# A change to a kernel

A Trainium2 kernel in Tile. Each change is traced through the code before it is run; then its result is given, and at the end why.

## The inputs

From the reference program:

~~~python
kernel_name = 'mk_perceiver_d1_seqx_r4_c046d2'
~~~

The reference program's inputs, by name, type and shape:

~~~text
x: float32 [128, 32, 512]
ctx_2048: float32 [128, 257, 512]
mask_BxSx4224_bf0: bool [128, 32, 1056]
L0_xattn_wq: float32 [512, 512]
L0_xattn_wk: float32 [512, 512]
L0_xattn_wv: float32 [512, 512]
L0_xattn_wo: float32 [512, 512]
L0_attn_attn_norm_w: float32 [512]
L0_attn_Wq: float32 [512, 512]
L0_attn_Wk: float32 [512, 512]
L0_attn_Wv: float32 [512, 512]
L0_attn_conv_q: float32 [512, 4]
L0_attn_conv_k: float32 [512, 4]
L0_attn_conv_v: float32 [512, 4]
L0_attn_Wbeta: float32 [32, 512]
L0_attn_out_norm_w: float32 [512]
L0_attn_Wout: float32 [512, 512]
L0_attn_mlp_norm_w: float32 [512]
L0_attn_Wgate: float32 [1408, 512]
L0_attn_Wup: float32 [1408, 512]
L0_attn_Wdown: float32 [512, 1408]
L0_ffn_w_gate: float32 [2048, 512]
L0_ffn_w_up: float32 [2048, 512]
L0_ffn_w_down: float32 [512, 2048]
~~~

## The kernel

This version passes the check below.

~~~python
import math
from contextlib import ExitStack
import concourse.bass as bass
import concourse.tile as tile
from concourse import mybir
from concourse.masks import make_identity
from concourse._compat import with_exitstack
FP = mybir.dt.float32
BF = mybir.dt.bfloat16
AF = mybir.ActivationFunctionType
ALU = mybir.AluOpType
AX = mybir.AxisListType
PSUM = bass.MemoryType.PSUM
DRAM = bass.MemoryType.DRAM
P = 128
D = 512
DC = D // P
NB = 128
T = 32
NT = NB * T
LC = 257
NK = LC + T
H = 32
HD = 16
TAPS = 4
FF = 1408
FC = FF // P
IF = 2048
IC = IF // P
LN_EPS = 1e-5
RMS_EPS = 1e-6
Q_EPS = 1e-5
MAGIC = 12582912.0
def bc(ap, n):
    return ap.unsqueeze(len(ap.shape)).to_broadcast([*ap.shape, n])
def pools(tc, *specs):
    stack = ExitStack()
    got = []
    for name, bufs, *space in specs:
        kw = {"space": space[0]} if space else {}
        got.append(stack.enter_context(tc.tile_pool(name=name, bufs=bufs, reuse_waits="tile", **kw)))
    return stack, got
class Ctx:
    def __init__(self, ctx, tc):
        self.tc, self.nc = tc, tc.nc
        nc = self.nc
        const = ctx.enter_context(tc.tile_pool(name="const", bufs=1))
        self.ident = const.tile([P, P], FP, name="ident")
        make_identity(nc, self.ident)
        self.identb = const.tile([P, P], BF, name="identb")
        nc.vector.tensor_copy(self.identb, self.ident)
        self.ones = const.tile([P, P], FP, name="ones")
        nc.vector.memset(self.ones, 1.0)
        self.ln_eps = const.tile([P, 1], FP, name="ln_eps")
        nc.vector.memset(self.ln_eps, LN_EPS)
        self.rms_eps = const.tile([P, 1], FP, name="rms_eps")
        nc.vector.memset(self.rms_eps, RMS_EPS)
    def mean_var(self, pool, x, mv):
        st = pool.tile([P, 6], FP, name="bn_st")
        self.nc.vector.bn_stats(st, x)
        self.nc.vector.bn_aggr(mv, st)
    def transposed(self, ps, x, ident, dtype=FP):
        rows, n = x.shape[0], x.shape[1] // P
        pt = ps.tile([P, n, rows], dtype, name="ps")
        for c in range(n):
            self.nc.tensor.transpose(pt[:, c, :], x[:, c * P : (c + 1) * P], ident[:rows, :rows])
        return pt
def load_rows(nc, dst, src):
    nc.sync.dma_start(dst, src.rearrange("(c p) n -> p c n", p=P))
def mixed(*steps):
    lists = [[0.0, total, s] for total, s in steps if s is not None]
    while lists:
        one = min(lists, key=lambda a: a[0] / a[1])
        cost = next(one[2], None)
        if cost is None:
            lists.remove(one)
        else:
            one[0] += cost
def part(steps, cost):
    done = 0.0
    while done < cost:
        c = next(steps, None)
        if c is None:
            return
        done += c
        yield c
def quantised_weights(g: Ctx, pool, st, ps, out, weights):
    nc = g.nc
    for (src, dst), sc in zip(weights, out):
        k, m = src.shape
        rows = src.rearrange("(c p) n -> p c n", p=P)
        pieces = [rows[:, c, n : n + D] for c in range(k // P) for n in range(0, m, D)]
        def load(piece):
            t = pool.tile([P, D], FP, name="raw", bufs=3)
            nc.sync.dma_start(t, piece)
            return t
        sums = st.tile([P, len(pieces)], FP, name="sums", bufs=1)
        for i, piece in enumerate(pieces):
            nc.vector.tensor_reduce(
                sums[:, i : i + 1], load(piece), AX.X, ALU.add, apply_absolute_value=True
            )
            yield
        tot = st.tile([P, 1], FP, name="tot", bufs=1)
        nc.vector.tensor_reduce(tot, sums, AX.X, ALU.add)
        pt = ps.tile([P, 1], FP, name="ps")
        nc.tensor.matmul(pt, g.ones, tot, start=True, stop=True)
        nc.vector.tensor_scalar(sc, pt, 1.0 / (k * m), Q_EPS, ALU.mult, ALU.max)
        inv = st.tile([P, 1], FP, name="inv", bufs=1)
        nc.vector.reciprocal(inv, sc)
        nc.vector.tensor_scalar_mul(sc, sc, 1.0 / 127.0)
        for i, piece in enumerate(pieces):
            t = load(piece)
            q = pool.tile([P, D], BF, name="qw")
            nc.vector.tensor_scalar(t, t, inv, 1.0, ALU.mult, ALU.min)
            nc.vector.tensor_scalar(t, t, -1.0, MAGIC, ALU.max, ALU.add)
            nc.vector.tensor_scalar(q, t, MAGIC, None, ALU.subtract)
            nc.gpsimd.dma_start(dst[:, i * D : (i + 1) * D], q)
            yield
def cross_attention(g: Ctx, x, ctx_kv, wqT, wkT, wvT, woT, x1, scales, ffn_weights):
    tc, nc = g.tc, g.nc
    SG = 512
    scale = 1.0 / math.sqrt(D)
    stack, (wp1, qp, wp2, sp, wp3, xp, cp, wk, st, ps) = pools(
        tc, ("a_w1", 1), ("a_q", 2), ("a_w2", 1), ("a_sg", 2), ("a_w3", 1), ("a_x", 8), ("a_ctx", 2),
        ("a_wk", 2), ("a_st", 4), ("a_ps", 8, PSUM),
    )
    with stack:
        def load_x(s):
            xt = []
            for i in range(SG // P):
                t = xp.tile([P, D], FP, name="xt")
                r = s * SG + i * P
                nc.sync.dma_start(t, x[r : r + P, :])
                xt.append(t)
            return xt
        def load_ctx(gi):
            b0 = gi * 4
            cx = cp.tile([P, 4, 2, D], FP, name="cx", bufs=3)
            nc.sync.dma_start(
                cx.rearrange("p b r d -> p b (r d)"),
                ctx_kv[b0 : b0 + 4, 0 : LC - 1, :].rearrange("b (p r) d -> p b (r d)", r=2),
            )
            cl = cp.tile([4, D], FP, name="cl")
            nc.sync.dma_start(cl, ctx_kv[b0 : b0 + 4, LC - 1, :])
            vx = cp.tile([T + 1, 4, D], FP, name="vx")
            nc.sync.dma_start(vx[T : T + 1], ctx_kv[b0 : b0 + 4, LC - 1, :].unsqueeze(0))
            return cx, cl, vx
        def keys(ctx_tiles, hT, kT, i):
            cx, cl, vx = ctx_tiles
            pv = ps.tile([P, D], FP, name="ps")
            for dc in range(DC):
                nc.tensor.matmul(
                    pv, hT[:, dc, i * P : (i + 1) * P], w["v"][:, dc, :],
                    start=dc == 0, stop=dc == DC - 1,
                )
            vn = wk.tile([P, D], FP, name="vn")
            nc.vector.tensor_copy(vn, pv)
            for j in range(4):
                nc.gpsimd.dma_start(vx[0:T, j, :], vn[j * T : (j + 1) * T, :])
            kall = cp.tile([P, DC, 4, NK], FP, name="kall", bufs=1)
            for j in range(4):
                for r in range(2):
                    pt = g.transposed(ps, cx[:, j, r, :], g.ident)
                    dst = kall[:, :, j, r * P : (r + 1) * P]
                    (nc.vector.tensor_copy if r else nc.scalar.copy)(dst, pt)
            pl = g.transposed(ps, cl, g.ident)
            nc.vector.tensor_copy(kall[:, :, :, NK - 1], pl)
            nc.gpsimd.tensor_copy(
                kall[:, :, :, 2 * P : 2 * P + T],
                kT[:, :, i * P : (i + 1) * P].rearrange("p c (b t) -> p c b t", b=4),
            )
            return kall
        def weights(kall, qT, i):
            sc = ps.tile([P, NK], FP, name="ps")
            for ec in range(DC):
                for j in range(4):
                    q0 = i * P + j * T
                    nc.tensor.matmul(
                        sc[j * T : (j + 1) * T, :], qT[:, ec, q0 : q0 + T], kall[:, ec, j, :],
                        start=ec == 0, stop=ec == DC - 1,
                    )
            nms = st.tile([P, 1], FP, name="nms")
            nc.vector.tensor_reduce(nms, sc, AX.X, ALU.max, negate=True)
            nc.vector.tensor_scalar_mul(nms, nms, scale)
            pr = wk.tile([P, NK], FP, name="pr")
            rs = st.tile([P, 1], FP, name="rs")
            nc.scalar.activation(pr, sc, AF.Exp, bias=nms, scale=scale, accum_out=rs)
            nc.vector.reciprocal(rs, rs)
            return pr, rs
        def turned(pr):
            pp = ps.tile([P, 3, P], FP, name="ps")
            for r in range(3):
                m = P if r < 2 else T + 1
                nc.tensor.transpose(pp[0:m, r, :], pr[:, r * P : r * P + m], g.ident)
            prT = wk.tile([P, 3, P], FP, name="prT")
            nc.scalar.copy(prT[:, 0:2, :], pp[:, 0:2, :])
            nc.vector.tensor_copy(prT[0 : T + 1, 2, :], pp[0 : T + 1, 2, :])
            return prT
        def values(cx, vx, prT, rinv):
            av = ps.tile([P, D], FP, name="ps")
            for r in range(3):
                for j in range(4):
                    js = slice(j * T, (j + 1) * T)
                    if r < 2:
                        lhsT, rhs = prT[:, r, js], cx[:, j, r, :]
                    else:
                        lhsT, rhs = prT[0 : T + 1, 2, js], vx[:, j, :]
                    nc.tensor.matmul(av[js, :], lhsT, rhs, start=r == 0, stop=r == 2)
            ao = wk.tile([P, D], FP, name="ao")
            nc.vector.tensor_scalar_mul(ao, av, rinv)
            return ao
        def flipped(ao):
            aoT = wk.tile([P, DC, P], FP, name="aoT")
            nc.scalar.copy(aoT, g.transposed(ps, ao, g.ident))
            return aoT
        def project(n, xt, aoT):
            po = ps.tile([P, D], FP, name="ps")
            for dc in range(DC):
                nc.tensor.matmul(
                    po, aoT[:, dc, :], w["o"][:, dc, :], start=dc == 0, stop=dc == DC - 1
                )
            xo = wk.tile([P, D], FP, name="xo")
            nc.vector.tensor_add(xo, po, xt)
            nc.gpsimd.dma_start(x1[n * P : (n + 1) * P, :], xo)
        xt = load_x(0)
        loaded, quantised = {0: load_ctx(0), 1: load_ctx(1)}, None
        soft, out = None, None
        w = {}
        for n, src, wp in (("q", wqT, wp1), ("k", wkT, wp1), ("v", wvT, wp2), ("o", woT, wp3)):
            w[n] = wp.tile([P, DC, D], FP, name=f"w{n}")
            load_rows(nc, w[n], src)
        for s in range(NT // SG):
            mv = st.tile([P, SG // P, 2], FP, name="mv")
            for i in range(SG // P):
                g.mean_var(st, xt[i], mv[:, i, :])
            rstd = st.tile([P, SG // P], FP, name="rstd")
            nc.scalar.activation(rstd, mv[:, :, 1], AF.Sqrt, bias=g.ln_eps)
            nc.vector.reciprocal(rstd, rstd)
            hT = sp.tile([P, DC, SG], FP, name="hT")
            for i in range(SG // P):
                xn = wk.tile([P, D], FP, name="xn")
                nc.vector.tensor_scalar(
                    xn, xt[i], mv[:, i, 0:1], rstd[:, i : i + 1], ALU.subtract, ALU.mult
                )
                nc.scalar.copy(hT[:, :, i * P : (i + 1) * P], g.transposed(ps, xn, g.ident))
            qT = sp.tile([P, DC, SG], FP, name="qT", bufs=1)
            kT = sp.tile([P, DC, SG], FP, name="kT", bufs=1)
            for wn, dst in ((w["q"], qT), (w["k"], kT)):
                for ec in range(DC):
                    pp = ps.tile([P, SG], FP, name="ps")
                    for dc in range(DC):
                        nc.tensor.matmul(
                            pp, wn[:, dc, ec * P : (ec + 1) * P], hT[:, dc, :],
                            start=dc == 0, stop=dc == DC - 1,
                        )
                    (nc.vector.tensor_copy if ec % 2 else nc.scalar.copy)(dst[:, ec, :], pp)
            if quantised is None:
                quantised = quantised_weights(g, qp, st, ps, scales, ffn_weights)
            xt_next = load_x(s + 1) if s + 1 < NT // SG else None
            for i in range(SG // P):
                n = s * (SG // P) + i
                kept = loaded.pop(n)
                kall = keys(kept, hT, kT, i)
                if soft is not None:
                    m, xm, (cx, _, vx), pr, rs = soft
                    prT = turned(pr)
                if out is not None:
                    project(*out)
                    out = None
                if soft is not None:
                    ao = values(cx, vx, prT, rs)
                if n + 2 < NT // P:
                    loaded[n + 2] = load_ctx(n + 2)
                for _ in range(2):
                    next(quantised, None)
                got = weights(kall, qT, i)
                if soft is not None:
                    out = m, xm, flipped(ao)
                for _ in range(2):
                    next(quantised, None)
                soft = n, xt[i], kept, *got
            xt = xt_next
        project(*out)
        m, xm, (cx, _, vx), pr, rs = soft
        project(m, xm, flipped(values(cx, vx, turned(pr), rs)))
SG = 512
NG = NT // SG
GT = SG // P
GB = SG // T
H4 = 4
NC8 = H // H4
HH = 8
TB = 256
NTL = TB // P
SOLVE = 82.0
def scaled_rows(nc, wp, name, norm, ws, engine=None):
    mul = engine.mul if engine else nc.vector.tensor_scalar_mul
    nw = wp.tile([P, DC], FP, name=name, bufs=1)
    nc.sync.dma_start(nw, norm.rearrange("(c p) -> p c", p=P))
    for t in ws:
        for dc in range(DC):
            mul(t[:, dc, :], t[:, dc, :], nw[:, dc : dc + 1])
class Substitution:
    def __init__(self, g, pool, ld, vd, ud):
        self.nc, self.pool, self.ld, self.vd, self.ud = g.nc, pool, ld, vd, ud
    def solve(self, gi):
        nc = self.nc
        L = self.pool.tile([P, T, H4, T + 1], FP, name="L")
        nc.sync.dma_start(
            L.rearrange("p s h t -> p (s h t)"),
            self.ld[gi].rearrange("c (b s) f -> (c b) (s f)", s=T),
        )
        W = self.pool.tile([P, T, H4, HD], FP, name="W", bufs=2)
        nc.sync.dma_start(
            W.rearrange("p t h v -> p (t h v)"),
            self.vd[gi].rearrange("c (b t) f -> (c b) (t f)", t=T),
        )
        for s in range(T):
            nc.vector.tensor_mul(W[:, s], W[:, s], bc(L[:, s, :, T], HD))
            n = T - 1 - s
            if n:
                pr = self.pool.tile([P, T - 1, H4, HD], FP, name="pr")
                nc.vector.tensor_mul(
                    pr[:, 0:n],
                    bc(L[:, s, :, s + 1 : T].rearrange("p h t -> p t h"), HD),
                    W[:, s].unsqueeze(1).to_broadcast([P, n, H4, HD]),
                )
                yield 0.3 + 0.07 * n
                nc.vector.tensor_sub(W[:, s + 1 :], W[:, s + 1 :], pr[:, 0:n])
            yield 0.1 + 0.07 * n
        nc.gpsimd.dma_start(
            self.ud[gi].rearrange("c (b t) f -> (c b) (t f)", t=T),
            W.rearrange("p t h v -> p (t h v)"),
        )
def delta_products(
    g: Ctx, x1, stats, norm_w, wqT, wkT, wvT, conv_q, conv_k, conv_v, wbT, heads, headsT, causal,
    ld, vd, pd, beside,
):
    tc, nc = g.tc, g.nc
    KT = 256
    stack, (xp, wp1, wk1, wp, st, wk, wp2, wk2, wp3, wk3, psp, psn, ps, psg) = pools(
        tc, ("b_x", 4), ("b_w1", 1), ("b_h", 2), ("b_w", 1), ("b_st", 4), ("b_k", 2), ("b_w2", 1),
        ("b_v", 1), ("b_m", 2), ("b_g", 3), ("b_pp", 3, PSUM), ("b_pn", 1, PSUM), ("b_ps", 2, PSUM),
        ("b_pg", 2, PSUM),
    )
    with stack:
        w, cw = {}, {}
        for n, src, p in (("k", wkT, wp1), ("q", wqT, wp1), ("v", wvT, wp2)):
            w[n] = p.tile([P, DC, D], FP, name=f"w{n}")
            load_rows(nc, w[n], src)
        w["b"] = wp.tile([P, DC, H], FP, name="wb")
        load_rows(nc, w["b"], wbT)
        for n, src in (("q", conv_q), ("k", conv_k), ("v", conv_v)):
            cw[n] = wp.tile([P, DC, TAPS], FP, name=f"cw{n}")
            nc.sync.dma_start(cw[n], src.rearrange("(c p) j -> p c j", p=P))
        hs = wp.tile([P, DC, H], FP, name="hs")
        nc.sync.dma_start(hs, heads.rearrange("(c p) h -> p c h", p=P))
        hsT = wp.tile([2 * H, DC, P], FP, name="hsT")
        for n in range(2):
            nc.sync.dma_start(hsT[n * H : (n + 1) * H], headsT.rearrange("h (c p) -> h c p", p=P))
        cm = wp.tile([P, T], FP, name="cm")
        nc.sync.dma_start(cm, causal)
        scaled_rows(nc, wp, "nw", norm_w, [w["k"], w["q"], w["v"], w["b"]])
        eps2 = wp.tile([P, 1], FP, name="eps2")
        nc.vector.memset(eps2, LN_EPS * RMS_EPS)
        tiny = wp.tile([P, 1], FP, name="tiny")
        nc.vector.memset(tiny, 1e-30)
        kqm = [wp3.tile([P, HH, 2, KT], FP, name=f"kqm{i}", bufs=1) for i in range(3)]
        for t in kqm:
            nc.gpsimd.memset(t, 0.0)
        turn = {"kqm": 0}
        def take(name, of):
            turn[name] += 1
            return of[turn[name] % len(of)]
        def load(gi):
            mv, _ = stats[gi]
            xt = []
            for i in range(GT):
                xt.append(xp.tile([P, D], FP, name="xt"))
                r0 = gi * SG + i * P
                nc.sync.dma_start(xt[i], x1[r0 : r0 + P, :])
                g.mean_var(st, xt[i], mv[:, i, :])
            return xt
        def factors(gi):
            mv, rs = stats[gi]
            nc.scalar.activation(rs[:, :, 0], mv[:, :, 1], AF.Sqrt, bias=g.ln_eps)
            nc.scalar.activation(
                rs[:, :, 1], mv[:, :, 1], AF.Sqrt, bias=eps2, scale=1.0 + RMS_EPS
            )
            nc.vector.reciprocal(rs, rs)
        def channels(hT, n, ec, dst):
            pp = psp.tile([P, GB, T], FP, name="pp")
            for dc in range(DC):
                nc.tensor.matmul(
                    pp.rearrange("p b t -> p (b t)"), w[n][:, dc, ec * P : (ec + 1) * P],
                    hT[:, dc, :], start=dc == 0, stop=dc == DC - 1,
                )
            acc = wk.tile([P, GB, T], FP, name="acc", bufs=3)
            nc.scalar.activation(acc, pp, AF.Copy, scale=cw[n][:, ec, TAPS - 1 : TAPS])
            for d in range(1, TAPS):
                nc.vector.scalar_tensor_tensor(
                    acc[:, :, d:], pp[:, :, : T - d], cw[n][:, ec, TAPS - 1 - d : TAPS - d],
                    acc[:, :, d:], ALU.mult, ALU.add,
                )
            nc.scalar.activation(acc, acc, AF.Silu)
            nc.scalar.activation(dst, acc.rearrange("p b t -> p (b t)"), AF.Silu)
        def lengths(kq, pn, ec):
            sq = wk.tile([P, 2, SG], FP, name="sq")
            nc.scalar.activation(sq, kq[:, ec], AF.Square)
            for n in range(2):
                nc.tensor.matmul(
                    pn[n * H : (n + 1) * H], hs[:, ec, :], sq[:, n],
                    start=ec == 0, stop=ec == DC - 1,
                )
        def store_v(gi, ec, v2):
            pv = ps.tile([P, GT, P], FP, name="ps")
            for i in range(GT):
                nc.tensor.transpose(pv[:, i, :], v2[:, i * P : (i + 1) * P], g.ident)
            vt = wk2.tile([P, GT, P], FP, name="vt", bufs=1)
            nc.scalar.copy(vt, pv)
            for c in range(2):
                nc.gpsimd.dma_start(
                    vd[gi, 2 * ec + c].rearrange("(i p) f -> p i f", p=P),
                    vt[:, :, c * P // 2 : (c + 1) * P // 2],
                )
        def unit(kq, rn, ec):
            for n in range(2):
                pr = ps.tile([P, SG], FP, name="ps")
                ns = slice(n * H, (n + 1) * H)
                nc.tensor.matmul(pr, hsT[ns, ec, :], rn[ns], start=True, stop=True)
                nc.vector.tensor_mul(kq[:, ec, n, :], kq[:, ec, n, :], pr)
        def masked(kq, ec, n):
            m = take("kqm", kqm)
            for h in range(HH):
                rows = slice(h * HD, (h + 1) * HD)
                nc.sync.dma_start(m[rows, h], kq[rows, ec, :, n * KT : (n + 1) * KT])
            return m
        def products(gi, kq, beta, ec, i, m):
            pg = psg.tile([P, HH, 2, T], FP, name="pg")
            for j in range(4):
                js = slice(j * T, (j + 1) * T)
                t0 = i * P + j * T
                nc.tensor.matmul(
                    pg[js], kq[:, ec, 0, t0 : t0 + T],
                    m[:, :, :, t0 % KT : t0 % KT + T], start=True, stop=True,
                )
            gk = wk3.tile([P, HH, T + 1], FP, name="gk")
            nc.scalar.copy(gk[:, :, 0:T], pg[:, :, 0, :])
            nc.gpsimd.tensor_copy(gk[:, :, T], beta[:, i, ec * HH : (ec + 1) * HH])
            nc.gpsimd.dma_start(
                ld[gi, 2 * ec : 2 * ec + 2, i * P : (i + 1) * P, :].rearrange("c r f -> r c f"),
                gk.rearrange("p (c h) t -> p c (h t)", c=2),
            )
            gq = wk3.tile([P, HH, T], FP, name="gq")
            nc.vector.tensor_mul(
                gq, pg[:, :, 1, :], cm.unsqueeze(1).to_broadcast([P, HH, T])
            )
            nc.gpsimd.dma_start(pd[gi, i, ec], gq.rearrange("p h t -> p (h t)"))
        pieces = [(ec, n) for ec in range(DC) for n in range(SG // KT)]
        per = KT // P
        todo = [(n, ec) for ec in range(DC) for n in "kq"] + [("v", ec) for ec in range(DC)]
        made, rows = {}, {}
        def a_round(gi):
            new, old = gi < NG, gi >= 1
            if old:
                kq0, rn0, beta0 = made.pop(gi - 1)
            held = []
            if new:
                mv, rs = stats[gi]
                xt = rows.pop(gi)
                hT = wk1.tile([P, DC, SG], FP, name="hT", bufs=1)
            for i in range(GT):
                if new:
                    hn = wk1.tile([P, D], FP, name="hn")
                    nc.vector.tensor_scalar(
                        hn, xt[i], mv[:, i, 0:1], rs[:, i, 1:2], ALU.subtract, ALU.mult
                    )
                    nc.scalar.copy(hT[:, :, i * P : (i + 1) * P], g.transposed(ps, hn, g.ident))
                if old:
                    unit(kq0, rn0, i)
                    while len(held) < len(kqm) and pieces[len(held)][0] <= i:
                        held.append(masked(kq0, *pieces[len(held)]))
                yield 3
            if new:
                beta = st.tile([P, GT, H], FP, name="beta", bufs=2)
                kq = wk3.tile([P, DC, 2, SG], FP, name="kq", bufs=2)
                pn = psn.tile([2 * H, SG], FP, name="pn")
                rn = wk.tile([2 * H, SG], FP, name="rn", bufs=1)
                made[gi] = kq, rn, beta
            v = {}
            done = 0
            for j, (n, ec) in enumerate(todo):
                if new:
                    if n == "v":
                        v[ec] = wk2.tile([P, SG], FP, name="v2", bufs=2)
                        channels(hT, n, ec, v[ec])
                    else:
                        channels(hT, n, ec, kq[:, ec, "kq".index(n), :])
                    if 3 <= j <= 9 and j % 2:
                        lengths(kq, pn, (j - 3) // 2)
                    if j == 6 and gi + 1 < NG:
                        rows[gi + 1] = load(gi + 1)
                    if j in (1, 3, 5, 7):
                        i = j // 2
                        pb = ps.tile([P, H], FP, name="ps")
                        for dc in range(DC):
                            nc.tensor.matmul(
                                pb, hT[:, dc, i * P : (i + 1) * P], w["b"][:, dc, :],
                                start=dc == 0, stop=dc == DC - 1,
                            )
                        nc.scalar.activation(beta[:, i, :], pb, AF.Tanh, scale=0.5)
                    if j == 8:
                        nc.vector.tensor_scalar(beta, beta, 0.5, 0.5, ALU.mult, ALU.add)
                    if j == 9:
                        nc.scalar.activation(rn, pn, AF.Sqrt, bias=tiny[0 : 2 * H])
                        nc.vector.reciprocal(rn, rn)
                        nc.vector.tensor_scalar_min(rn, rn, 1e12)
                        if gi + 1 < NG:
                            factors(gi + 1)
                    if ec and n == "v":
                        store_v(gi, ec - 1, v.pop(ec - 1))
                if old:
                    upto = (j + 1) * GT * DC // len(todo)
                    while done < upto:
                        k = done // per
                        c, half = pieces[k]
                        products(gi - 1, kq0, beta0, c, half * per + done % per, held[k])
                        done += 1
                        if done % per == 0 and len(held) < len(pieces):
                            held.append(masked(kq0, *pieces[len(held)]))
                yield 5
            if new:
                store_v(gi, DC - 1, v.pop(DC - 1))
        rows[0] = load(0)
        factors(0)
        for gi in range(NG + 1):
            mixed((3.0 * GT + 5.0 * len(todo), a_round(gi)), *beside(gi))
def delta_out_mlp(
    g: Ctx, x1, stats, onorm_w, woT, pd, ud, norm_w, wgT, wuT, wdT, x2, solving
):
    tc, nc = g.tc, g.nc
    NBL = NT // TB
    stack, (bp, wp1, wk, wp2, wk2, wp, mp, xp, st, ps, psn, psm) = pools(
        tc, ("c_b", 1), ("c_w1", 1), ("c_wk", 2), ("c_w2", 1), ("c_h", 2), ("c_w", 1), ("c_m", 1),
        ("c_x", 3 * NTL), ("c_st", 4), ("c_ps", 2, PSUM), ("c_pn", 1, PSUM), ("c_pm", 5, PSUM),
    )
    with stack:
        pe = [bp.tile([P, 2, 4, HH, T], FP, name=f"pe{i}") for i in range(2)]
        um = [bp.tile([P, H // 2, 2, 2 * HD], FP, name=f"um{i}") for i in range(2)]
        for t in (*pe, *um):
            nc.gpsimd.memset(t, 0.0)
        wg = wp1.tile([P, DC, FF], FP, name="wg")
        wo = wk.tile([P, DC, D], FP, name="wo", bufs=1)
        load_rows(nc, wo, woT)
        wu = wp2.tile([P, DC, FF], FP, name="wu")
        scaled_rows(nc, st, "onw", onorm_w, [wo])
        wd = wp.tile([P, FC, D], FP, name="wd")
        inv_d = wp.tile([P, 1], FP, name="inv_d")
        nc.vector.memset(inv_d, 1.0 / D)
        turn = {"pe": 0, "um": 0}
        ready = {}
        def take(name, of):
            turn[name] += 1
            return of[turn[name] % len(of)]
        def back(b):
            gi, i0 = b * TB // SG, b * NTL % GT
            mv, rs = stats[gi]
            oT = wk.tile([P, NTL, DC, P], FP, name="oT", bufs=1)
            pm = psn.tile([P, NTL], FP, name="pm")
            xs = []
            for i in range(NTL):
                gt = i0 + i
                u = wk.tile([P, D], FP, name="u")
                nc.sync.dma_start(
                    u.rearrange("p (c f) -> p c f", c=NC8),
                    ud[gi, :, gt * P : (gt + 1) * P, :].rearrange("c r f -> r c f"),
                )
                m = take("um", um)
                uv = u.rearrange("p (a e v) -> p a e v", e=2, v=HD)
                for e in range(2):
                    nc.gpsimd.tensor_copy(m[:, :, e, e * HD : (e + 1) * HD], uv[:, :, e, :])
                po = ps.tile([P, DC, P], FP, name="ps")
                for c in range(DC):
                    if c % 2 == 0:
                        q2 = take("pe", pe)
                        for j in range(4):
                            js = slice(j * T, (j + 1) * T)
                            nc.sync.dma_start(
                                q2[js, :, j].rearrange("r c h t -> r c (h t)"),
                                pd[gi, gt, c : c + 2, js].rearrange("c r f -> r c f"),
                            )
                    q = q2[:, c % 2]
                    for e in range(2):
                        for a in range(4):
                            nc.tensor.matmul(
                                po[a * 32 : (a + 1) * 32, c, :].rearrange("p (j t) -> p j t", t=T),
                                m[:, 4 * c + a, e, :], q[:, :, 2 * a + e, :],
                                start=e == 0, stop=e == 1,
                            )
                xs.append(xp.tile([P, D], FP, name="xs"))
                r0 = b * TB + i * P
                nc.sync.dma_start(xs[i], x1[r0 : r0 + P, :])
                nc.scalar.copy(oT[:, i], po)
                yield 2
                osq = wk.tile([P, DC, P], FP, name="sq")
                nc.scalar.activation(osq, po, AF.Square)
                nc.vector.tensor_add(osq[:, 0:2], osq[:, 0:2], osq[:, 2:4])
                nc.vector.tensor_add(osq[:, 0], osq[:, 0], osq[:, 1])
                nc.tensor.matmul(pm[:, i : i + 1], osq[:, 0], inv_d, start=True, stop=True)
                yield 2
            ro = st.tile([P, NTL], FP, name="ro")
            nc.scalar.activation(ro, pm, AF.Sqrt, bias=g.rms_eps)
            nc.vector.reciprocal(ro, ro)
            ms = st.tile([P, NTL], FP, name="ms")
            ys = []
            for i in range(NTL):
                y = wk.tile([P, D], FP, name="y")
                nc.vector.tensor_scalar(
                    y, xs[i], mv[:, i0 + i, 0:1], rs[:, i0 + i, 0:1], ALU.subtract, ALU.mult
                )
                pw = ps.tile([P, D], FP, name="ps")
                for dc in range(DC):
                    nc.tensor.matmul(
                        pw, oT[:, i, dc, :], wo[:, dc, :], start=dc == 0, stop=dc == DC - 1
                    )
                nc.vector.scalar_tensor_tensor(y, pw, ro[:, i : i + 1], y, ALU.mult, ALU.add)
                sq = wk.tile([P, D], FP, name="sq")
                nc.scalar.activation(sq, y, AF.Square, accum_out=ms[:, i : i + 1])
                nc.gpsimd.tensor_add(xs[i], xs[i], y)
                ys.append(y)
                yield 2
            r = st.tile([P, NTL], FP, name="r")
            nc.scalar.activation(r, ms, AF.Sqrt, bias=g.rms_eps, scale=1.0 / D)
            nc.vector.reciprocal(r, r)
            hT = wk2.tile([P, DC, TB], FP, name="hT")
            for i in range(NTL):
                nc.vector.tensor_scalar_mul(ys[i], ys[i], r[:, i : i + 1])
                nc.scalar.copy(hT[:, :, i * P : (i + 1) * P], g.transposed(ps, ys[i], g.ident))
                yield 2
            ready[b] = hT, xs
        def mlp(b):
            hT, xs = ready.pop(b)
            mT = mp.tile([P, FC, TB], FP, name="mT")
            for fc in range(FC):
                fs = slice(fc * P, (fc + 1) * P)
                pg = psm.tile([P, TB], FP, name="pm")
                for dc in range(DC):
                    nc.tensor.matmul(pg, wg[:, dc, fs], hT[:, dc, :], start=dc == 0, stop=dc == DC - 1)
                pu = psm.tile([P, TB], FP, name="pm")
                for dc in range(DC):
                    nc.tensor.matmul(pu, wu[:, dc, fs], hT[:, dc, :], start=dc == 0, stop=dc == DC - 1)
                sg = wk2.tile([P, TB], FP, name="sg")
                nc.scalar.activation(sg, pg, AF.Silu)
                nc.vector.tensor_mul(mT[:, fc, :], pu, sg)
                yield 3.5
            for i in range(NTL):
                pd = psm.tile([P, D], FP, name="pm")
                for fc in range(FC):
                    nc.tensor.matmul(
                        pd, mT[:, fc, i * P : (i + 1) * P], wd[:, fc, :],
                        start=fc == 0, stop=fc == FC - 1,
                    )
                xo = wk2.tile([P, D], FP, name="xo")
                nc.vector.tensor_add(xo, pd, xs[i])
                r0 = b * TB + i * P
                nc.gpsimd.dma_start(x2[r0 : r0 + P, :], xo)
                yield 9.5
        first = back(0)
        for _ in range(2):
            next(first)
        for t, src in ((wg, wgT), (wu, wuT), (wd, wdT)):
            load_rows(nc, t, src)
        scaled_rows(nc, st, "mnw", norm_w, [wg, wu], nc.scalar)
        mixed((16.0, first))
        for b in range(NBL):
            mixed(
                (3.5 * FC + 9.5 * NTL, mlp(b)),
                (16.0, back(b + 1) if b + 1 < NBL else None),
                *solving(b),
            )
def hadamard_ffn(g: Ctx, x2, had, ffn, out):
    tc, nc = g.tc, g.nc
    c1, c2 = 1.0 / math.sqrt(D), 1.0 / math.sqrt(IF)
    NG = IF // D
    stack, (st, xp, mp1, wk, wk1, mp, ps) = pools(
        tc, ("d_st", 6), ("d_x", 10), ("d_m1", 2), ("d_wk", 3), ("d_wk1", 3), ("d_m", 2),
        ("d_ps", 8, PSUM),
    )
    with tc.tile_pool(name="d_w", bufs=1, side="right", reuse_waits="tile") as wp, stack:
        w = []
        for i, (dst, sc) in enumerate(ffn):
            w.append((wp.tile([P, IF * D // P], BF, name=f"wq{i}"), sc))
            nc.sync.dma_start(w[i][0], dst)
        (wg, sg), (wu, su), (wd, sd) = w
        wg = wg.rearrange("p (c n) -> p c n", c=DC)
        wu = wu.rearrange("p (c n) -> p c n", c=DC)
        wd = wd.rearrange("p (c n) -> p c n", c=IC)
        hd = wp.tile([P, P], FP, name="hd")
        nc.sync.dma_start(hd, had)
        magic = wp.tile([P, 1], FP, name="magic")
        nc.vector.memset(magic, MAGIC)
        def load(i):
            t = xp.tile([P, D], FP, name="xt")
            nc.sync.dma_start(t, x2[i * P : (i + 1) * P, :])
            return t
        def butterflies(a, b):
            n = a.shape[1] // P
            step = 1
            while step < n:
                i = a.rearrange("p (a c d) -> p a c d", c=2, d=step * P)
                o = b.rearrange("p (a c d) -> p a c d", c=2, d=step * P)
                nc.vector.tensor_add(o[:, :, 0, :], i[:, :, 0, :], i[:, :, 1, :])
                nc.vector.tensor_sub(o[:, :, 1, :], i[:, :, 0, :], i[:, :, 1, :])
                a, b, step = b, a, 2 * step
            return a
        def rotated(xT, c0):
            pr = ps.tile([P, D], FP, name="ps")
            for c in range(DC):
                nc.tensor.matmul(
                    pr[:, c * P : (c + 1) * P], xT[:, c0 + c, :], hd, start=True, stop=True
                )
            return pr
        def scales(mx, c):
            m = st.tile([P, 1], FP, name="m")
            nc.vector.tensor_scalar(m, mx, c, Q_EPS, ALU.mult, ALU.max)
            qs = st.tile([P, 1], FP, name="qs")
            nc.vector.reciprocal(qs, m)
            nc.vector.tensor_scalar_mul(qs, qs, 127.0 * c)
            return m, qs
        def rounded(q, pr, qs):
            t = wk.tile([P, D], FP, name="t")
            nc.scalar.activation(t, pr, AF.Identity, bias=magic, scale=qs)
            nc.vector.tensor_scalar(q, t, MAGIC, None, ALU.subtract)
        def statistics(i):
            mv = st.tile([P, 4, 2], FP, name="mv")
            for k in range(4):
                g.mean_var(st, x[i + k], mv[:, k, :])
            rstd = st.tile([P, 4], FP, name="rstd")
            nc.scalar.activation(rstd, mv[:, :, 1], AF.Sqrt, bias=g.ln_eps)
            nc.vector.reciprocal(rstd, rstd)
            for k in range(4):
                stats[i + k] = mv[:, k, 0:1], rstd[:, k : k + 1]
        def normed(i):
            mean, rstd = stats.pop(i)
            z = wk1.tile([P, D], FP, name="z")
            nc.vector.tensor_scalar(z, x[i], mean, rstd, ALU.subtract, ALU.mult)
            z = butterflies(z, wk1.tile([P, D], FP, name="zb"))
            zT = wk1.tile([P, DC, P], FP, name="zT")
            nc.scalar.copy(zT, g.transposed(ps, z, g.ident))
            return rotated(zT, 0)
        def integers(pr):
            mx = st.tile([P, 1], FP, name="mx")
            nc.vector.tensor_reduce(mx, pr, AX.X, ALU.max, apply_absolute_value=True)
            m, qs = scales(mx, c1)
            q = wk1.tile([P, D], BF, name="q")
            rounded(q, pr, qs)
            qT = wk1.tile([P, DC, P], BF, name="qT")
            nc.scalar.copy(qT, g.transposed(ps, q, g.identb, BF))
            f = st.tile([P, 2], FP, name="f")
            nc.vector.tensor_mul(f[:, 0:1], m, sg)
            nc.vector.tensor_mul(f[:, 1:2], m, su)
            return qT, f
        def middle(qT, f):
            m = mp.tile([P, IF], FP, name="m")
            for k in range(NG):
                ks = slice(k * D, (k + 1) * D)
                pg = ps.tile([P, D], FP, name="ps")
                for dc in range(DC):
                    nc.tensor.matmul(pg, qT[:, dc, :], wg[:, dc, ks], start=dc == 0, stop=dc == DC - 1)
                pu = ps.tile([P, D], FP, name="ps")
                for dc in range(DC):
                    nc.tensor.matmul(pu, qT[:, dc, :], wu[:, dc, ks], start=dc == 0, stop=dc == DC - 1)
                s = wk.tile([P, D], FP, name="s")
                nc.scalar.activation(s, pg, AF.Silu, scale=f[:, 0:1])
                nc.vector.scalar_tensor_tensor(m[:, ks], pu, f[:, 1:2], s, ALU.mult, ALU.mult)
            return m
        def rotate(m):
            mT = mp.tile([P, IC, P], FP, name="mT")
            for k in range(NG):
                pt = g.transposed(ps, m[:, k * D : (k + 1) * D], g.ident)
                nc.scalar.copy(mT[:, k * DC : (k + 1) * DC, :], pt)
            return [rotated(mT, k * DC) for k in range(NG)]
        def last_integers(pr):
            mx = st.tile([P, NG], FP, name="mx4")
            for k in range(NG):
                nc.vector.tensor_reduce(
                    mx[:, k : k + 1], pr[k], AX.X, ALU.max, apply_absolute_value=True
                )
            mx1 = st.tile([P, 1], FP, name="mx")
            nc.vector.tensor_reduce(mx1, mx, AX.X, ALU.max)
            mm, qs = scales(mx1, c2)
            q = mp1.tile([P, IF], BF, name="q2")
            for k in range(NG):
                rounded(q[:, k * D : (k + 1) * D], pr[k], qs)
            f = st.tile([P, 1], FP, name="fd")
            nc.vector.tensor_mul(f, mm, sd)
            return q, f
        def finish(i, x, q, f):
            qT = mp1.tile([P, IC, P], BF, name="q2T")
            for k in range(2):
                pt = g.transposed(ps, q[:, k * IF // 2 : (k + 1) * IF // 2], g.identb, BF)
                nc.scalar.copy(qT[:, k * IC // 2 : (k + 1) * IC // 2, :], pt)
            pd = ps.tile([P, D], FP, name="ps")
            for c in range(IC):
                nc.tensor.matmul(pd, qT[:, c, :], wd[:, c, :], start=c == 0, stop=c == IC - 1)
            xo = wk.tile([P, D], FP, name="xo")
            nc.vector.scalar_tensor_tensor(xo, pd, f, x, ALU.mult, ALU.add)
            nc.gpsimd.dma_start(out[i * P : (i + 1) * P, :], xo)
        n = NT // P
        x, stats = {i: load(i) for i in range(4)}, {}
        statistics(0)
        f, m, q = integers(normed(0)), {}, {}
        for i in range(n + 2):
            if i % 4 == 1 and i + 3 < n:
                for k in range(4):
                    x[i + 3 + k] = load(i + 3 + k)
                statistics(i + 3)
            if i < n:
                m[i] = middle(*f)
            if i + 1 < n:
                pr = normed(i + 1)
            if 0 <= i - 1 < n:
                pr4 = rotate(m.pop(i - 1))
            if i + 1 < n:
                f = integers(pr)
            if i < n:
                m[i] = butterflies(m[i], mp.tile([P, IF], FP, name="mb"))
            if 0 <= i - 2:
                finish(i - 2, x.pop(i - 2), *q.pop(i - 2))
            if 0 <= i - 1 < n:
                q[i - 1] = last_integers(pr4)
@with_exitstack
def perceiver_block(
    ctx: ExitStack, tc: tile.TileContext,
    x, ctx_kv, xwqT, xwkT, xwvT, xwoT,
    attn_norm_w, wqT, wkT, wvT, conv_q, conv_k, conv_v, wbT, out_norm_w, woT,
    mlp_norm_w, wgT, wuT, wdT, fgT, fuT, fdT, had, heads, headsT, causal, out,
):
    g = Ctx(ctx, tc)
    nc = tc.nc
    dram = ctx.enter_context(tc.tile_pool(name="dram", bufs=1, space=DRAM))
    x1 = dram.tile([NT, D], FP, name="x1")
    x2 = dram.tile([NT, D], FP, name="x2")
    ld = dram.tile([NG, NC8, GB * T, H4 * (T + 1)], FP, name="ld")
    vd = dram.tile([NG, NC8, GB * T, H4 * HD], FP, name="vd")
    ud = dram.tile([NG, NC8, GB * T, H4 * HD], FP, name="ud")
    pd = dram.tile([NG, GT, DC, P, HH * T], FP, name="pd")
    fq = [dram.tile([P, IF * D // P], BF, name=f"fq{i}") for i in range(3)]
    keep = ctx.enter_context(tc.tile_pool(name="keep", bufs=1))
    scales = [keep.tile([P, 1], FP, name=f"sc{i}") for i in range(3)]
    stats = [
        (keep.tile([P, GT, 2], FP, name=f"mv{i}"), keep.tile([P, GT, 2], FP, name=f"rs{i}"))
        for i in range(NG)
    ]
    cross_attention(
        g, x, ctx_kv, xwqT, xwkT, xwvT, xwoT, x1, scales, list(zip((fgT, fuT, fdT), fq))
    )
    with tc.tile_pool(name="s_l", bufs=1, side="right", reuse_waits="tile") as sp:
        substitution = Substitution(g, sp, ld, vd, ud)
        running = {}
        def solving(g0, half):
            if half == 0:
                running[g0] = substitution.solve(g0)
                return [(SOLVE / 2, part(running[g0], SOLVE / 2))]
            return [(SOLVE / 2, running.pop(g0))]
        def beside_products(gi):
            if gi == 2:
                running[0] = substitution.solve(0)
            if 2 <= gi < NG:
                share = SOLVE / (NG - 2)
                return [(share, part(running[0], share) if gi < NG - 1 else running.pop(0))]
            return solving(1, 0) if gi == NG else []
        def beside_mlp(b):
            if b == 0:
                return solving(1, 1)
            return solving(2 + (b - 1) // 2, (b - 1) % 2) if 2 + (b - 1) // 2 < NG else []
        delta_products(
            g, x1, stats, attn_norm_w, wqT, wkT, wvT, conv_q, conv_k, conv_v, wbT,
            heads, headsT, causal, ld, vd, pd, beside_products,
        )
        delta_out_mlp(
            g, x1, stats, out_norm_w, woT, pd, ud, mlp_norm_w, wgT, wuT, wdT, x2, beside_mlp
        )
    hadamard_ffn(g, x2, had, list(zip(fq, scales)), out)
def hadamard(n):
    import numpy as np
    h = np.ones((1, 1), np.float32)
    while len(h) < n:
        h = np.block([[h, h], [h, -h]])
    return h
def kernel(**inputs):
    import numpy as _np
    import concourse.bacc as _bacc
    import concourse.tile as _tile
    from concourse import mybir as _mybir
    from concourse.bass_utils import run_bass_kernel_spmd as _run
    def t(name):
        return _np.ascontiguousarray(_np.asarray(inputs[name]).T)
    def a(name):
        return _np.ascontiguousarray(inputs[name])
    given = {
        "x": a("x").reshape(NT, D),
        "ctx": a("ctx_2048"),
        **{f"x_{n}T": t(f"L0_xattn_{n}") for n in ("wq", "wk", "wv", "wo")},
        "attn_norm": a("L0_attn_attn_norm_w"),
        **{f"{n}T": t(f"L0_attn_{n}") for n in ("Wq", "Wk", "Wv")},
        **{n: a(f"L0_attn_{n}") for n in ("conv_q", "conv_k", "conv_v")},
        "WbetaT": t("L0_attn_Wbeta"),
        "out_norm": a("L0_attn_out_norm_w"),
        "WoutT": t("L0_attn_Wout"),
        "mlp_norm": a("L0_attn_mlp_norm_w"),
        **{f"{n}T": t(f"L0_attn_{n}") for n in ("Wgate", "Wup", "Wdown")},
        **{f"f_{n}T": t(f"L0_ffn_{n}") for n in ("w_gate", "w_up", "w_down")},
        "had": hadamard(P),
        "heads": _np.kron(_np.eye(H), _np.ones((HD, 1))).astype(_np.float32),
        "headsT": _np.kron(_np.eye(H), _np.ones((1, HD))).astype(_np.float32),
        "causal": _np.tile(_np.triu(_np.ones((T, T))), (P // T, 1)).astype(_np.float32),
    }
    nc = _bacc.Bacc("TRN2", target_bir_lowering=False, num_devices=1)
    arrays, args = {}, []
    for name, v in given.items():
        arrays[f"in_{name}_dram"] = v
        args.append(
            nc.dram_tensor(
                f"in_{name}_dram", v.shape, _mybir.dt.from_np(v.dtype), kind="ExternalInput"
            ).ap()
        )
    out = nc.dram_tensor("out_0_dram", (NT, D), _mybir.dt.float32, kind="ExternalOutput").ap()
    with _tile.TileContext(nc) as tc:
        perceiver_block(tc, *args, out)
    r = _run(nc, [arrays], core_ids=[0])
    return _np.asarray(r.results[0]["out_0_dram"]).reshape(NB, T, D)
~~~

## The check

Each version is built for the chip and then run in the instruction-level simulator with its race detector on. The run must end, and the outputs must be finite and agree with the reference within bounds. A version can fail by a data race, a semaphore race, a deadlock, NaN or inf, wrong values, a read of memory that it has not written, or a refusal by the build. The simulator fills memory that was never written with NaN and refuses most reads of bytes that still belong to an earlier tile. Tile gives a tile its slot at its first write; tiles of one tag take their slots in the order in which the code first writes them, while other ready work may be reordered; a deadlock over slots is found when the kernel is built. The race detector takes semaphore waits and drains, with what follows from them, as order. Queue order serves between TensorE's matmuls and transposes, except in the row-tile case below; on another engine it does not order a compute instruction's write after an earlier compute instruction's read, whatever the distance. It also counts as data races, when nothing orders them, two engines on one PSUM bank and 32-partition quadrant, reads included; two matmuls from different row tiles of one tiling mode into one bank and quadrant; and two Pool instructions in which different Q7 cores both read or both write the same 16 partitions, the cores being counted from each operand's start partition. A wait on an engine's compute instruction covers its earlier compute instructions. Most reads of SBUF or PSUM bytes last written under another tensor's name are refused, padding included.

## Change 1, to the kernel above

~~~diff
--- before.py
+++ after.py
@@ -76,6 +76,16 @@
             lists.remove(one)
         else:
             one[0] += cost
+def butterflies(nc, a, b):
+    n = a.shape[1] // P
+    step = 1
+    while step < n:
+        i = a.rearrange("p (a c d) -> p a c d", c=2, d=step * P)
+        o = b.rearrange("p (a c d) -> p a c d", c=2, d=step * P)
+        nc.vector.tensor_add(o[:, :, 0, :], i[:, :, 0, :], i[:, :, 1, :])
+        nc.vector.tensor_sub(o[:, :, 1, :], i[:, :, 0, :], i[:, :, 1, :])
+        a, b, step = b, a, 2 * step
+    return a
 def part(steps, cost):
     done = 0.0
     while done < cost:
@@ -536,7 +546,7 @@
         for gi in range(NG + 1):
             mixed((3.0 * GT + 5.0 * len(todo), a_round(gi)), *beside(gi))
 def delta_out_mlp(
-    g: Ctx, x1, stats, onorm_w, woT, pd, ud, norm_w, wgT, wuT, wdT, x2, solving
+    g: Ctx, x1, stats, onorm_w, woT, pd, ud, norm_w, wgT, wuT, wdT, x2, z2, mv2, solving
 ):
     tc, nc = g.tc, g.nc
     NBL = NT // TB
@@ -662,8 +672,13 @@
                     )
                 xo = wk2.tile([P, D], FP, name="xo")
                 nc.vector.tensor_add(xo, pd, xs[i])
-                r0 = b * TB + i * P
-                nc.gpsimd.dma_start(x2[r0 : r0 + P, :], xo)
+                n = b * NTL + i
+                nc.gpsimd.dma_start(x2[n * P : (n + 1) * P, :], xo)
+                g.mean_var(st, xo, mv2[:, n, :])
+                z = wk2.tile([P, D], FP, name="z", bufs=1)
+                nc.vector.tensor_scalar(z, xo, mv2[:, n, 0:1], None, ALU.subtract)
+                z = butterflies(nc, z, wk2.tile([P, D], FP, name="zb", bufs=1))
+                nc.gpsimd.dma_start(z2[n * P : (n + 1) * P, :], z)
                 yield 9.5
         first = back(0)
         for _ in range(2):
@@ -678,12 +693,12 @@
                 (16.0, back(b + 1) if b + 1 < NBL else None),
                 *solving(b),
             )
-def hadamard_ffn(g: Ctx, x2, had, ffn, out):
+def hadamard_ffn(g: Ctx, x2, z2, mv2, had, ffn, out):
     tc, nc = g.tc, g.nc
     c1, c2 = 1.0 / math.sqrt(D), 1.0 / math.sqrt(IF)
     NG = IF // D
     stack, (st, xp, mp1, wk, wk1, mp, ps) = pools(
-        tc, ("d_st", 6), ("d_x", 10), ("d_m1", 2), ("d_wk", 3), ("d_wk1", 3), ("d_m", 2),
+        tc, ("d_st", 6), ("d_x", 4), ("d_m1", 2), ("d_wk", 3), ("d_wk1", 3), ("d_m", 2),
         ("d_ps", 8, PSUM),
     )
     with tc.tile_pool(name="d_w", bufs=1, side="right", reuse_waits="tile") as wp, stack:
@@ -699,20 +714,10 @@
         nc.sync.dma_start(hd, had)
         magic = wp.tile([P, 1], FP, name="magic")
         nc.vector.memset(magic, MAGIC)
-        def load(i):
-            t = xp.tile([P, D], FP, name="xt")
-            nc.sync.dma_start(t, x2[i * P : (i + 1) * P, :])
+        def load(i, src, name):
+            t = xp.tile([P, D], FP, name=name)
+            nc.sync.dma_start(t, src[i * P : (i + 1) * P, :])
             return t
-        def butterflies(a, b):
-            n = a.shape[1] // P
-            step = 1
-            while step < n:
-                i = a.rearrange("p (a c d) -> p a c d", c=2, d=step * P)
-                o = b.rearrange("p (a c d) -> p a c d", c=2, d=step * P)
-                nc.vector.tensor_add(o[:, :, 0, :], i[:, :, 0, :], i[:, :, 1, :])
-                nc.vector.tensor_sub(o[:, :, 1, :], i[:, :, 0, :], i[:, :, 1, :])
-                a, b, step = b, a, 2 * step
-            return a
         def rotated(xT, c0):
             pr = ps.tile([P, D], FP, name="ps")
             for c in range(DC):
@@ -725,33 +730,24 @@
             nc.vector.tensor_scalar(m, mx, c, Q_EPS, ALU.mult, ALU.max)
             qs = st.tile([P, 1], FP, name="qs")
             nc.vector.reciprocal(qs, m)
-            nc.vector.tensor_scalar_mul(qs, qs, 127.0 * c)
+            nc.vector.tensor_scalar(qs, qs, c, 127.0, ALU.mult, ALU.mult)
             return m, qs
         def rounded(q, pr, qs):
             t = wk.tile([P, D], FP, name="t")
             nc.scalar.activation(t, pr, AF.Identity, bias=magic, scale=qs)
             nc.vector.tensor_scalar(q, t, MAGIC, None, ALU.subtract)
-        def statistics(i):
-            mv = st.tile([P, 4, 2], FP, name="mv")
-            for k in range(4):
-                g.mean_var(st, x[i + k], mv[:, k, :])
-            rstd = st.tile([P, 4], FP, name="rstd")
-            nc.scalar.activation(rstd, mv[:, :, 1], AF.Sqrt, bias=g.ln_eps)
-            nc.vector.reciprocal(rstd, rstd)
-            for k in range(4):
-                stats[i + k] = mv[:, k, 0:1], rstd[:, k : k + 1]
-        def normed(i):
-            mean, rstd = stats.pop(i)
-            z = wk1.tile([P, D], FP, name="z")
-            nc.vector.tensor_scalar(z, x[i], mean, rstd, ALU.subtract, ALU.mult)
-            z = butterflies(z, wk1.tile([P, D], FP, name="zb"))
+        def statistics(ns):
+            nc.scalar.activation(rstd[:, ns], mv2[:, ns, 1], AF.Sqrt, bias=g.ln_eps)
+            nc.vector.reciprocal(rstd[:, ns], rstd[:, ns])
+            nc.vector.tensor_scalar_mul(rstd[:, ns], rstd[:, ns], c1)
+        def turned(i):
             zT = wk1.tile([P, DC, P], FP, name="zT")
-            nc.scalar.copy(zT, g.transposed(ps, z, g.ident))
+            nc.scalar.copy(zT, g.transposed(ps, z.pop(i), g.ident))
             return rotated(zT, 0)
-        def integers(pr):
+        def integers(i, pr):
             mx = st.tile([P, 1], FP, name="mx")
             nc.vector.tensor_reduce(mx, pr, AX.X, ALU.max, apply_absolute_value=True)
-            m, qs = scales(mx, c1)
+            m, qs = scales(mx, rstd[:, i : i + 1])
             q = wk1.tile([P, D], BF, name="q")
             rounded(q, pr, qs)
             qT = wk1.tile([P, DC, P], BF, name="qT")
@@ -807,24 +803,28 @@
             nc.vector.scalar_tensor_tensor(xo, pd, f, x, ALU.mult, ALU.add)
             nc.gpsimd.dma_start(out[i * P : (i + 1) * P, :], xo)
         n = NT // P
-        x, stats = {i: load(i) for i in range(4)}, {}
-        statistics(0)
-        f, m, q = integers(normed(0)), {}, {}
+        late = n - NTL
+        rstd = wp.tile([P, n], FP, name="rstd")
+        z = {i: load(i, z2, "zt") for i in range(3)}
+        x = {}
+        statistics(slice(0, late))
+        f, m, q = integers(0, turned(0)), {}, {}
         for i in range(n + 2):
-            if i % 4 == 1 and i + 3 < n:
-                for k in range(4):
-                    x[i + 3 + k] = load(i + 3 + k)
-                statistics(i + 3)
+            if i + 3 < n:
+                z[i + 3] = load(i + 3, z2, "zt")
             if i < n:
+                x[i] = load(i, x2, "xt")
                 m[i] = middle(*f)
+            if i == n // 2:
+                statistics(slice(late, n))
             if i + 1 < n:
-                pr = normed(i + 1)
+                pr = turned(i + 1)
             if 0 <= i - 1 < n:
                 pr4 = rotate(m.pop(i - 1))
             if i + 1 < n:
-                f = integers(pr)
+                f = integers(i + 1, pr)
             if i < n:
-                m[i] = butterflies(m[i], mp.tile([P, IF], FP, name="mb"))
+                m[i] = butterflies(nc, m[i], mp.tile([P, IF], FP, name="mb"))
             if 0 <= i - 2:
                 finish(i - 2, x.pop(i - 2), *q.pop(i - 2))
             if 0 <= i - 1 < n:
@@ -845,9 +845,11 @@
     vd = dram.tile([NG, NC8, GB * T, H4 * HD], FP, name="vd")
     ud = dram.tile([NG, NC8, GB * T, H4 * HD], FP, name="ud")
     pd = dram.tile([NG, GT, DC, P, HH * T], FP, name="pd")
+    z2 = dram.tile([NT, D], FP, name="z2")
     fq = [dram.tile([P, IF * D // P], BF, name=f"fq{i}") for i in range(3)]
     keep = ctx.enter_context(tc.tile_pool(name="keep", bufs=1))
     scales = [keep.tile([P, 1], FP, name=f"sc{i}") for i in range(3)]
+    mv2 = keep.tile([P, NT // P, 2], FP, name="mv2")
     stats = [
         (keep.tile([P, GT, 2], FP, name=f"mv{i}"), keep.tile([P, GT, 2], FP, name=f"rs{i}"))
         for i in range(NG)
@@ -879,9 +881,10 @@
             heads, headsT, causal, ld, vd, pd, beside_products,
         )
         delta_out_mlp(
-            g, x1, stats, out_norm_w, woT, pd, ud, mlp_norm_w, wgT, wuT, wdT, x2, beside_mlp
+            g, x1, stats, out_norm_w, woT, pd, ud, mlp_norm_w, wgT, wuT, wdT, x2, z2, mv2,
+            beside_mlp,
         )
-    hadamard_ffn(g, x2, had, list(zip(fq, scales)), out)
+    hadamard_ffn(g, x2, z2, mv2, had, list(zip(fq, scales)), out)
 def hadamard(n):
     import numpy as np
     h = np.ones((1, 1), np.float32)
~~~

### Trace

1. The diff in order.
 - `butterflies` moves to module level and takes `nc`.
 - `delta_out_mlp` gains `z2, mv2`. After `xo`, its `mlp` generator adds `mean_var` into `mv2[:, n, :]`, tiles `z` and `zb` (pool c_h, bufs=1) and a DMA into `z2`.
 - `d_x` drops from 10 to 4 buffers and now has two tags, `xt` and `zt`.
 - `scales` takes a float or a [P,1] operand as `c`.
 - `statistics` works on column slices of a new `rstd` [128, 32] in d_w. `normed` becomes `turned`, and `integers` takes the index.
 - The main loop loads `z` three tiles ahead and `x` in its own trip.
 - `z2` joins the dram pool and `mv2` [128, 32, 2] joins `keep`.

2. Butterfly result: which buffer does it return? With a width of 512, `n = 4`. At step 1, `z` is read and `zb` is written, then the names swap. At step 2, `zb` is read and `z` is written, then they swap again with step = 4. The return is `a`, which is `z`, fully written. `nc.gpsimd.dma_start(z2[n * P : (n + 1) * P, :], z)` therefore sends finished data. For `m[i]`, width 2048 gives n = 16 and four steps, so the result is again the first buffer, as with the nested version.

3. Indices in `mlp`: `n = b * NTL + i` with NTL = 2 and NBL = 16. Trip b = 0 gives 0 and 1, b = 7 gives 14 and 15, and b = 15 gives 30 and 31. The old row `b * TB + i * P` equals `n * P`, so x2 is unchanged. All 32 row blocks of `z2` and all 32 columns of `mv2` are written, each before the `hadamard_ffn` code that reads them. The local `n` lives inside the generator and shadows nothing used there.

4. Single-slot tags: can `z` and `zb` lock up? The first write of `z` for the next tile waits on the DMA to `z2`, which waits only on the DVE butterflies of the current tile. `zb` is last read by the step-2 add and sub. Nothing earlier in the code depends on the later `z`, so no cycle forms. `xo` keeps two slots and is now held by `bn_stats`, the subtraction and the DMA, all written before the next `xo`.

5. Same-engine hazards in the added block: the step-2 writes of `z` follow the step-1 reads of `z` on the Vector engine, and `bn_aggr` feeds `mv2[:, n, 0:1]` straight into the subtraction as a pointer scalar. The Trainium skill, on VectorE, says that the DRAIN does not make a same-engine read after write safe for such a [P,1] operand. These are all tiles from pools with no critical section around them, so their accesses are recorded and the semaphores generated. All operands start at partition 0, so no two-input quadrant case arises.

6. Space in the MLP phase, bytes per partition:
 - c_b 24576, wg 22528, c_wk 24576, wu 22528.
 - c_h was 14336 and becomes 18432.
 - c_w 22560, c_m 11264, c_x 12288, c_st about 600.
 - These come to about 159.4 thousand. The right-side s_l adds 16896 + 16384 + 7936 = 41216, and const with keep about 2200.
 - The total is near 202.8 thousand against about 212,800, leaving about 10 KB.

 In the last phase, d_x goes from 10 × 2048 to two tags of 4 × 2048, which is smaller, and `rstd` adds 128.

7. Are four `zt` slots enough? Tiles 0, 1 and 2 are loaded, and `turned(0)` pops 0. Trip 0 loads 3, and `turned(1)` pops 1. Trip 15 loads 18 while 16 and 17 are held, then pops 16. Trip 28 loads 31, and trip 30 pops 31. At most three are unread, and a reused slot belongs to a tile four loads back whose transposes were already written. The key exists at each pop.

8. Are four `xt` slots enough? `x[i]` is loaded in trip i and popped by `finish(i - 2, ...)` two trips later. In trip 16, tiles 14, 15 and 16 are live. Tile 17 uses the fourth slot, and tile 18 needs that of tile 14, whose last reader was in trip 16. Trips 32 and 33 finish 30 and 31 without loading.

9. Does `rstd` have every column before its use? `late = 32 - 2 = 30`. `statistics(slice(0, late))` fills columns 0 to 29 before `integers(0, ...)`. At i == 16, columns 30 and 31 are filled. Their first reads are `integers(30, pr)` in trip 29 and `integers(31, pr)` in trip 30. `mv2[:, ns, 1]` is a strided SBUF view of dim-0 partitions, legal for an ACTIVATE, and every column it names was written by `bn_aggr`. The in-place `reciprocal` and the multiplication by `c1` touch the same slice only.

10. Arithmetic: is the scaling still complete, and never applied twice? `z2` holds the butterflied x − mean, and `rotated` finishes the 512-point transform by the 128-point matrix. The old maximum times `c1` was taken after scaling by 1/σ. Now `mx * rstd` has `rstd` = c1/σ, so `m` is the same quantity, including the floor `Q_EPS`. `qs = (1/m) * rstd * 127` multiplies the unscaled `pr`, matching the old integers except for rounding order. A positive row factor commutes with the maximum of absolute values. `f = m * sg` needs no change. For the second quantisation `c` is the float `c2`, and `c2 * 127` is applied as before.

11. Operand legality: `tensor_scalar(m, mx, c, Q_EPS, ALU.mult, ALU.max)` mixes a [P,1] fp32 pointer and an immediate, as `inv, 1.0` does in the weight quantiser. `tensor_scalar(qs, qs, c, 127.0, ...)` has the same form. The subtraction in `mlp` uses one pointer with `None`. No Pool instruction touches PSUM, and no new narrow PSUM write appears.

12. PSUM: `turned` takes one `ps` for the transposes and one for the rotation, exactly the two that `normed` took, at the same place in the trip. First-write order and holders in the 8-slot tag do not move. The new block in `mlp` reads `xo` in SBUF and adds no bank access.

13. DRAM order: `z2` is written from the Pool queue and read from SP. The Trainium skill, on DMA, says queue placement does not order such a pair and only the completion semaphore does. Both sides are accesses to one pool tile, so the wait is generated, as for `x2`. The later load of `x[i]` removes no wait.

14. Weighing: no step found a fault. The riskiest new access is the pointer read `rstd[:, i : i + 1]` for the last two rows, closed by `if i == n // 2: statistics(slice(late, n))` thirteen trips ahead of the use. The remaining doubt lies in changed rounding moving a few integers, and in unseen builder details. The forecast is a pass.

Verdict before the run: it passes the check (chance of passing: 90 in 100).

### Result

The version deadlocked.

~~~text
DeadlockException: Deadlock detected!
Tile mv2_89 (needed by I-11191, InstBNStatsAggregate from kernel.py::61) is waiting for a slot of tag 'mv2' (without tag= or offset=, a tile's tag is its name) of pool 'keep' (bufs=1); all of that tag's slots are held by mv2_94.
Tile xs_12174 (needed by I-12175, InstDMACopy from kernel.py::612) is waiting for a slot of tag 'xs' (without tag= or offset=, a tile's tag is its name) of pool 'c_x' (bufs=6); all of that tag's slots are held by xs_10914, xs_11034, xs_11348, xs_11468, xs_11740, xs_11860.
Tile xo_11608 (needed by I-11609, InstTensorTensor from kernel.py::674) is waiting for a slot of tag 'xo' (without tag= or offset=, a tile's tag is its name) of pool 'c_h' (bufs=2); all of that tag's slots are held by xo_11186, xo_11239.
Tile u_13347 (needed by I-13348, InstDMACopy from kernel.py::584) is waiting for a slot of tag 'u' (without tag= or offset=, a tile's tag is its name) of pool 'c_wk' (bufs=2); all of that tag's slots are held by u_12955, u_13075.
Tile pm_12467 (needed by I-12468, InstMatmult from kernel.py::669) is waiting for a slot of tag 'pm' (without tag= or offset=, a tile's tag is its name) of pool 'c_pm' (bufs=5); all of that tag's slots are held by pm_11596, pm_11641, pm_12000, pm_12053, pm_12422.
If the tiles on a line above must be live at the same time, raise bufs= for their tag or give some of them another tag.
  line 932, in kernel: with _tile.TileContext(nc) as tc:
~~~

## Trying a fix

The first line of the message says that `mv2_89`, needed by `bn_aggr`, waits for the one slot of tag `mv2` in `keep`, held by `mv2_94`. Without `tag=` or `offset=`, a tile's tag is its name. The added `name="mv2"` repeats what `name=f"mv{i}"` already gives at i = 2, so two tiles share one slot. The statistics tile is first written by `load(2)` in `delta_products` and last read by `back(4)` and `back(5)`, since `gi` is `b * TB // SG`. The other one is first needed by `mlp(0)`. Its wait holds both `xo` slots and blocks `mlp(1)`; the six held `xs` tiles likely belong to `back(1)` to `back(3)`, so `back(4)` cannot reach its reads. A repair can give the new tile its own tag. More buffers would also enlarge every `mv` slot of that tag needlessly; a distinct name suffices.

~~~diff
--- before.py
+++ after.py
@@ -850,5 +850,5 @@
     keep = ctx.enter_context(tc.tile_pool(name="keep", bufs=1))
     scales = [keep.tile([P, 1], FP, name=f"sc{i}") for i in range(3)]
-    mv2 = keep.tile([P, NT // P, 2], FP, name="mv2")
+    mv2 = keep.tile([P, NT // P, 2], FP, name="x2_mv")
     stats = [
         (keep.tile([P, GT, 2], FP, name=f"mv{i}"), keep.tile([P, GT, 2], FP, name=f"rs{i}"))
~~~

The tag `x2_mv` occurs nowhere else in `keep`, whose other names are `sc0` to `sc2`, `mv0` to `mv7` and `rs0` to `rs7`. `mlp(0)` then gets its slot at once, and the waits on `xo`, `xs`, `u` and `pm` lose their root. The extra tag costs at most a few hundred bytes against about 5.7 KB spare in the tightest phase, `cross_attention`. What remains is a fault that the deadlock hid, such as changed rounding of the integers; that seems unlikely. Chance of passing: 90 in 100.

The patched version passed the check.

The pass bears out the shared tag as the fault and shows no second one behind it, in rounding or in space; the patched version was not run on a chip. The patch cures the fault: it renames one tile, adds no order and gives up no part of the change. The remark that more buffers would enlarge the slots is not right: a slot already has the size of the largest tile of its tag, and more buffers would add slots of that size. That the six `xs` tiles belong to `back(1)` to `back(3)` was marked likely, and the run does not settle it.

## Why change 1 failed

The rule is stated in the message itself: without `tag=` or `offset=` a tile's tag is its name, and tiles of one tag share that tag's `bufs` slots. Before the change, every name in `keep` was distinct, each `sc`, `mv` and `rs` with its own index. The statistics of the last phase stood under the name `mv` in another pool, `d_st`.

On a chip. The build stops while the instructions are being ordered, so no program exists and nothing reaches a chip.

The trace in hindsight. Step 1 listed "`mv2` [128, 32, 2] joins `keep`" without its tag, and step 3 settled only which columns are written and when. Neither compared the new name with the formatted names in the same pool, as if a fresh variable meant a fresh slot. The diff's own context prints `name=f"mv{i}"` two lines below the new line, and `NG = NT // SG` gives 8, so `mv2` is among the names.

Step 4's "so no cycle forms" weighed only `z` and `zb`. It listed the subtraction among the readers of `xo`, but did not ask whether the `mv2` write in front of it could get a slot. Step 3's claim that the columns are written before their use holds for the order of the code, but the first of those writes waits for a slot that is never freed. Step 14 named `rstd` as the riskiest access, whereas the deciding one was the first write of `mv2`.

To carry over. When a change adds a tile to a pool, compare its tag, which is its name unless `tag=` or `offset=` is given, with those already in that pool, expanding formatted names such as `f"mv{i}"` over their range. Tiles that share a tag and must be live at the same time may not outnumber its `bufs` slots.
